# Rescheduling of the fused two-layer GNN kernel: adjacency scaling moved and single-buffered, completion of the H1 activation carried into the next trip, layer-norm apply step moved to ScalarE

A Trainium2 kernel in Tile, reviewed for correctness before it was run.

## The reference

~~~python
import numpy as np
import jax
import jax.numpy as jnp
def _softmax(x, axis=-1):
    return jax.nn.softmax(x, axis=axis)
def _gelu(x):
    return jax.nn.gelu(x, approximate=True)
def _silu(x):
    return jax.nn.silu(x)
def _sigmoid(x):
    return jax.nn.sigmoid(x)
def _layernorm(x, axis=-1, eps=1e-5):
    m = jnp.mean(x, axis=axis, keepdims=True)
    v = jnp.var(x, axis=axis, keepdims=True)
    return (x - m) / jnp.sqrt(v + eps)
def _scatter_add(tgt, idx, src, axis=0):
    return tgt.at[idx].add(src)
def _segment_sum(src, seg, n):
    return jax.ops.segment_sum(src, seg, n)
kernel_name = 'mk_adj_resnorm_d2_adj_512_2768ad'
def setup_inputs(seed: int = 0):
    np.random.seed(seed)
    _w = jnp.asarray
    def _rec_inputs():
        import jax
        import jax.numpy as jnp
        _gk = jax.random.key(seed)
        x = -0.0003929 + 0.9999 * jax.random.normal(jax.random.fold_in(_gk, 1), (128, 128, 512), jnp.float32)
        _a = jax.random.bernoulli(jax.random.fold_in(_gk, 2), 0.0625, (128, 128, 128))
        _a = jnp.logical_or(_a, jnp.swapaxes(_a, -1, -2))
        _a = jnp.logical_or(_a, jnp.eye(128, dtype=bool))
        _af = _a.astype(jnp.float32)
        _af = _af * jax.random.uniform(jax.random.fold_in(_gk, 3), (128, 128, 128), jnp.float32, 0.05, 1)
        adj = _af
        return x, adj
    x, adj = _rec_inputs()
    def _L0_gnn_setup():
        import jax, jax.numpy as jnp
        import numpy as np
        EPS = 1e-06
        key = jax.random.key(seed)
        k1, k2, k3 = jax.random.split(key, 3)
        B, N, F, O = (8, 4096, 512, 512)
        x = jax.random.normal(k1, (B, N, F), dtype=jnp.float32)
        adj = jax.random.uniform(k2, (B, N, N), dtype=jnp.float32)
        W = jax.random.normal(k3, (O, 2 * F), dtype=jnp.float32) * (1.0 / np.sqrt(2 * F))
        return {'x': x, 'adj': adj, 'W': W}
    _L0_gnn_all = _L0_gnn_setup()
    _L0_gnn_in = {k: v for k, v in _L0_gnn_all.items() if k in ('W', )}
    del _L0_gnn_all
    def _L1_gnn_setup():
        import jax, jax.numpy as jnp
        import numpy as np
        B, N, F_IN, F_HID, F_OUT = (32, 1024, 512, 512, 512)
        def _gcn_layer(x, adj, W, b):
            support = jnp.einsum('bnf,fh->bnh', x, W)
            return jnp.einsum('bnm,bmh->bnh', adj, support) + b
        key = jax.random.key(seed)
        ks = jax.random.split(key, 8)
        def xavier(k, fan_in, fan_out):
            bound = float(np.sqrt(6.0 / (fan_in + fan_out)))
            return jax.random.uniform(k, (fan_in, fan_out), jnp.float32, -bound, bound)
        return {'batch_graph': jax.random.normal(ks[0], (B, N, F_IN), jnp.float32), 'adj': jax.random.uniform(ks[1], (B, N, N), jnp.float32), 'W1': xavier(ks[2], F_IN, F_HID), 'b1': jnp.zeros((F_HID,), jnp.float32), 'W2': xavier(ks[3], F_HID, F_HID), 'b2': jnp.zeros((F_HID,), jnp.float32), 'W3': xavier(ks[4], F_HID, F_OUT), 'b3': jnp.zeros((F_OUT,), jnp.float32)}
    _L1_gnn_all = _L1_gnn_setup()
    _L1_gnn_in = {k: v for k, v in _L1_gnn_all.items() if k in ('W1', 'b1', 'W2', 'b2', 'W3', 'b3', )}
    del _L1_gnn_all
    return {
        "x": x,
        "adj": adj,
        "L0_gnn_W": _L0_gnn_in["W"],
        "L1_gnn_W1": _L1_gnn_in["W1"],
        "L1_gnn_b1": _L1_gnn_in["b1"],
        "L1_gnn_W2": _L1_gnn_in["W2"],
        "L1_gnn_b2": _L1_gnn_in["b2"],
        "L1_gnn_W3": _L1_gnn_in["W3"],
        "L1_gnn_b3": _L1_gnn_in["b3"],
    }
def reference(x, adj, L0_gnn_W, L1_gnn_W1, L1_gnn_b1, L1_gnn_W2, L1_gnn_b2, L1_gnn_W3, L1_gnn_b3):
    import jax
    import jax.numpy as jnp
    def _L0_gnn_ref(x, adj, W):
        import jax, jax.numpy as jnp
        import numpy as np
        EPS = 1e-06
        deg = jnp.sum(adj, axis=-1, keepdims=True)
        agg = jnp.einsum('bij,bjf->bif', adj, x) / jnp.maximum(deg, EPS)
        cat = jnp.concatenate([x, agg], axis=2)
        out = jnp.einsum('bnf,of->bno', cat, W)
        return jax.nn.relu(out)
    def _L1_gnn_ref(batch_graph, adj, W1, b1, W2, b2, W3, b3):
        import jax, jax.numpy as jnp
        import numpy as np
        B, N, F_IN, F_HID, F_OUT = (32, 1024, 512, 512, 512)
        def _gcn_layer(x, adj, W, b):
            support = jnp.einsum('bnf,fh->bnh', x, W)
            return jnp.einsum('bnm,bmh->bnh', adj, support) + b
        x = jax.nn.relu(_gcn_layer(batch_graph, adj, W1, b1))
        x = jax.nn.relu(_gcn_layer(x, adj, W2, b2))
        out = _gcn_layer(x, adj, W3, b3)
        return out
    x = _layernorm(x + _L0_gnn_ref(x, adj, L0_gnn_W), axis=-1)
    x = _layernorm(x + _L1_gnn_ref(x, adj, L1_gnn_W1, L1_gnn_b1, L1_gnn_W2, L1_gnn_b2, L1_gnn_W3, L1_gnn_b3), axis=-1)
    return x
~~~

## The kernel before

This version passed the check below.

~~~python
from contextlib import ExitStack
import concourse.bass as bass
import concourse.tile as tile
from concourse import mybir
from concourse._compat import with_exitstack
F32 = mybir.dt.float32
AF = mybir.ActivationFunctionType
OP = mybir.AluOpType
AX = mybir.AxisListType
P = 128
G = 4
DEG_EPS = 1e-6
LN_EPS = 1e-5
@with_exitstack
def gnn_resnorm_kernel(
    ctx: ExitStack,
    tc: tile.TileContext,
    x: bass.AP,
    xT: bass.AP,
    adj: bass.AP,
    adjT: bass.AP,
    w0T: bass.AP,
    w1: bass.AP,
    b1: bass.AP,
    w2: bass.AP,
    b2: bass.AP,
    w3: bass.AP,
    b3: bass.AP,
    out: bass.AP,
):
    nc = tc.nc
    NG, _, _, F = x.shape
    C = F // P
    H = F // 2
    assert F == 512 and x.shape[1] == P and x.shape[2] == G
    consts = ctx.enter_context(tc.tile_pool(name="consts", bufs=1))
    loads = ctx.enter_context(tc.tile_pool(name="loads", bufs=2))
    work = ctx.enter_context(tc.tile_pool(name="work", bufs=1))
    small = ctx.enter_context(tc.tile_pool(name="small", bufs=4))
    dram = ctx.enter_context(tc.tile_pool(name="dram", bufs=4, space=bass.MemoryType.DRAM))
    psum = ctx.enter_context(tc.tile_pool(name="psum", bufs=8, space=bass.MemoryType.PSUM))
    X, XT, AT, AR, AH, R = {}, {}, {}, {}, {}, {}
    XA, Y, U, G1, GA, H1, HA, S2, H2, KA, S3, OUT = ({} for _ in range(12))
    CHAIN = {}
    def pinned(ins):
        return tc.keep_in_program_order(ins)
    def add(dst, a, b, op=OP.add, engine=None):
        return (engine or nc.vector).tensor_tensor(dst, a, b, op=op)
    def weight(w, name):
        t = consts.tile([P, C, F], F32, tag=name, name=name)
        nc.sync.dma_start(t, w.rearrange("(c p) o -> p c o", p=P))
        return t
    def weight_blocks(w, name):
        b00, b01 = w[:, 0:2, 0:H], w[:, 0:2, H:F]
        b10, b11 = w[:, 2:4, 0:H], w[:, 2:4, H:F]
        t = consts.tile([P, 3, 2, H], F32, tag=f"{name}_t", name=f"{name}_t")
        t2, t3, t4 = (t[:, i] for i in range(3))
        add(t3, b11, b01, OP.subtract)
        add(b01, b01, b00, OP.subtract)
        add(t2, b11, b01, OP.subtract)
        add(t4, b10, t2, OP.subtract)
        return {1: b00, 2: b10, 3: b11, 4: t4, 5: b01, 6: t2, 7: t3}
    def data_blocks(t, name, pin=False):
        a00, a01 = t[:, 0:2, 0:2, :], t[:, 2:4, 0:2, :]
        a10, a11 = t[:, 0:2, 2:4, :], t[:, 2:4, 2:4, :]
        s = work.tile([P, 3, 2, 2, P], F32, tag="xs" if pin else "as", name=f"{name}_s", bufs=1 if pin else 2)
        s1, s2, s4 = (s[:, i] for i in range(3))
        for dst, a, b, op in (
            (s1, a10, a11, OP.add),
            (s2, s1, a00, OP.subtract),
            (a10, a00, a10, OP.subtract),
            (s4, a01, s2, OP.subtract),
        ):
            ins = add(dst, a, b, op, nc.gpsimd)
            if pin:
                pinned(ins)
        return {1: a00, 2: a01, 3: s4, 4: a11, 5: s1, 6: s2, 7: a10}
    def bias_cols(b, name):
        t = consts.tile([P, C], F32, tag=name, name=name)
        nc.sync.dma_start(t, b.rearrange("(c p) -> p c", p=P))
        return t
    def load(q):
        XT[q] = loads.tile([P, C, G, P], F32, tag="xT", name=f"xT_{q}")
        pinned(nc.sync.dma_start(XT[q], xT[q]))
        AR[q] = loads.tile([P, G, P], F32, tag="ar", name=f"ar_{q}")
        pinned(nc.sync.dma_start(AR[q], adj[q]))
        AT[q] = loads.tile([P, G, P], F32, tag="at", name=f"at_{q}", bufs=3)
        pinned(nc.sync.dma_start(AT[q], adjT[q]))
    def load_rows(q):
        X[q] = loads.tile([P, G, F], F32, tag="x", name=f"x_{q}", bufs=1)
        pinned(nc.sync.dma_start(X[q], x[q]))
    def degrees(q):
        d = small.tile([P, G], F32, tag="deg", name=f"deg_{q}")
        pinned(nc.vector.tensor_reduce(d, AR[q], axis=AX.X, op=OP.add))
        pinned(nc.vector.tensor_scalar(d, d, DEG_EPS, None, op0=OP.max))
        pinned(nc.vector.reciprocal(d, d))
        dd = dram.tile([G, P], F32, tag="dd", name=f"dd_{q}")
        pinned(nc.sync.dma_start(dd.rearrange("g i -> i g"), d))
        R[q] = loads.tile([P, G, P], F32, tag="r", name=f"r_{q}", bufs=1)
        pinned(
            nc.sync.dma_start(
                R[q], bass.AP(tensor=dd.tensor, offset=dd.offset, ap=[[0, P], [P, G], [1, P]])
            )
        )
    def normalized(q):
        AH[q] = loads.tile([P, G, P], F32, tag="ah", name=f"ah_{q}")
        pinned(nc.vector.tensor_tensor(AH[q], AT[q], R[q], op=OP.mult))
    neg_half = consts.tile([P, 2], F32, tag="neg_half", name="neg_half")
    nc.vector.memset(neg_half, -0.5)
    wb_raw = weight(w0T[F : 2 * F], "wb")
    load(0)
    wa_raw = weight(w0T[0:F], "wa")
    wb_sb = weight_blocks(wb_raw, "wb")
    XA[0] = data_blocks(XT[0], "x_0", pin=True)
    wa_sb = weight_blocks(wa_raw, "wa")
    degrees(0)
    load_rows(0)
    w1_raw = weight(w1, "w1")
    b1_sb = bias_cols(b1, "b1")
    w2_raw = weight(w2, "w2")
    b2_sb = bias_cols(b2, "b2")
    w3_raw = weight(w3, "w3")
    b3_sb = consts.tile([P, F], F32, tag="b3", name="b3")
    nc.sync.dma_start(b3_sb, bass.AP(tensor=b3.tensor, offset=b3.offset, ap=[[0, P], [1, F]]))
    normalized(0)
    w1_sb = weight_blocks(w1_raw, "w1")
    w2_sb = weight_blocks(w2_raw, "w2")
    w3_sb = weight_blocks(w3_raw, "w3")
    def bank(name):
        return psum.tile([P, 2, H], F32, tag="ps", name=name)
    def copied(p, name):
        t = work.tile([P, 2, H], F32, tag="s", name=name, bufs=6)
        nc.scalar.copy(t, p)
        return t
    def product(p, a, b, k, start, transposed):
        for o in range(2):
            for c in range(2):
                if transposed:
                    lhsT, rhs = b[k][:, c, o * P : (o + 1) * P], a[k][:, c].rearrange("p g n -> p (g n)")
                else:
                    lhsT, rhs = a[k][:, c, o, :], b[k][:, c, :]
                nc.tensor.matmul(
                    p[:, o, :], lhsT, rhs, start=start and o == 0 and c == 0, stop=c == 1, skip_group_check=True
                )
    def aggregate(p, q, m, n):
        for j in range(2):
            g = 2 * m + j
            nc.tensor.matmul(
                p[:, j, :], AH[q][:, g, :], Y[q][:, g, n * H : (n + 1) * H],
                start=False, stop=True, skip_group_check=True,
            )
    def wino_a(key, a, b, c00, c11, transposed=False, inner=None):
        py, pz, px = bank(f"{key}_y"), bank(f"{key}_z"), bank(f"{key}_x")
        product(py, a, b, 1, True, transposed)
        s1 = copied(py, f"{key}_s1")
        product(pz, a, b, 5, True, transposed)
        product(py, a, b, 6, False, transposed)
        s2 = copied(py, f"{key}_s2")
        product(px, a, b, 2, True, transposed)
        if inner is not None:
            add(s2, s2, pz)
            inner(px, 0, 0)
        c00(s1, px)
        product(py, a, b, 7, False, transposed)
        s3 = copied(py, f"{key}_s3")
        if inner is None:
            c11(s3, pz)
        CHAIN[key] = py, pz, s2, s3
    def wino_b(key, a, b, c10, c01, c11=None, transposed=False, inner=None):
        py, pz, s2, s3 = CHAIN.pop(key)
        if inner is not None:
            inner(pz, 1, 1)
            c11(s3, pz)
        product(py, a, b, 4, False, transposed)
        if inner is not None:
            inner(py, 1, 0)
        c10(py)
        if inner is not None:
            pv = bank(f"{key}_v")
            product(pv, a, b, 3, True, transposed)
            inner(pv, 0, 1)
            c01(s2, pv)
        else:
            product(pz, a, b, 3, False, transposed)
            c01(s2, pz)
    def rows(t, m, n):
        return t[:, 2 * m : 2 * m + 2, n * H : (n + 1) * H]
    def cols(t, m, n):
        return t[:, 2 * n : 2 * n + 2, 2 * m : 2 * m + 2, :]
    def sums_to(t, m, n):
        return lambda s, p: add(rows(t, m, n), p, s)
    def layernorm(t, gs, name, store=None):
        k = len(gs)
        mv = small.tile([P, k, 2], F32, tag="mv", name=f"mv_{name}")
        for i, g in enumerate(gs):
            st = small.tile([P, 6], F32, tag="st", name=f"st_{name}_{i}")
            nc.vector.bn_stats(st, t[:, g, :])
            nc.vector.bn_aggr(mv[:, i, :], st)
        rstd = small.tile([P, 2, k], F32, tag="rstd", name=f"rstd_{name}")
        nc.gpsimd.tensor_scalar(rstd[:, 0, :], mv[:, :, 1], LN_EPS, None, op0=OP.add)
        nc.gpsimd.tensor_tensor(rstd[:, 1, :], rstd[:, 0, :], neg_half[:, 0:k], op=OP.pow)
        for i, g in enumerate(gs):
            nc.vector.tensor_scalar(
                t[:, g, :], t[:, g, :], mv[:, i, 0:1], rstd[:, 1, i : i + 1], op0=OP.subtract, op1=OP.mult
            )
    def seg_y_a(q):
        Y[q] = work.tile([P, G, F], F32, tag="row", name=f"y_{q}", bufs=2)
        wino_a(f"y_{q}", XA[q], wb_sb, sums_to(Y[q], 0, 0), sums_to(Y[q], 1, 1))
    def seg_y_b(q):
        wino_b(
            f"y_{q}", XA[q], wb_sb, lambda p: nc.scalar.copy(rows(Y[q], 1, 0), p), sums_to(Y[q], 0, 1)
        )
    def residual(q, m, n):
        def f(s, p):
            u = rows(U[q], m, n)
            add(u, p, s)
            nc.vector.scalar_tensor_tensor(u, u, 0.0, rows(X[q], m, n), op0=OP.max, op1=OP.add)
        return f
    def seg_l0_a(q):
        U[q] = work.tile([P, G, F], F32, tag="u", name=f"u_{q}", bufs=2)
        wino_a(
            f"l0_{q}", XA[q], wa_sb, residual(q, 0, 0), None,
            inner=lambda p, m, n: aggregate(p, q, m, n),
        )
    def seg_l0_b(q):
        wino_b(
            f"l0_{q}", XA[q], wa_sb,
            lambda p: nc.vector.scalar_tensor_tensor(
                rows(U[q], 1, 0), p, 0.0, rows(X[q], 1, 0), op0=OP.max, op1=OP.add
            ),
            residual(q, 0, 1),
            residual(q, 1, 1),
            inner=lambda p, m, n: aggregate(p, q, m, n),
        )
        for m in range(2):
            layernorm(U[q], (2 * m, 2 * m + 1), f"0_{q}_{m}")
    def seg_g1(q, gs):
        if gs[0] == 0:
            G1[q] = work.tile([P, C, G, P], F32, tag="T", name=f"g1_{q}", bufs=2)
        for g in gs:
            p = bank(f"g1_{q}_{g}").rearrange("p a (b n) -> p (a b) n", n=P)
            for c in range(C):
                nc.tensor.matmul(p[:, c, :], U[q][:, g, c * P : (c + 1) * P], AT[q][:, g, :], start=True, stop=True)
            nc.scalar.copy(G1[q][:, :, g, :], p)
        if gs[-1] == G - 1:
            GA[q] = data_blocks(G1[q], f"g1_{q}")
    def with_b3(q):
        for g in range(G):
            pinned(add(U[q][:, g, :], U[q][:, g, :], b3_sb, OP.add, nc.gpsimd))
    def relu_cols(q, c, m0, m1):
        t = H1[q][:, c, 2 * m0 : 2 * m1, :]
        nc.scalar.activation(t, t, AF.Relu, bias=b1_sb[:, c : c + 1])
    def sums_cols(q, m, n):
        def f(s, p):
            add(cols(H1[q], m, n), p.rearrange("p o (g n) -> p o g n", n=P), s.rearrange("p o (g n) -> p o g n", n=P))
            if (m, n) == (0, 0):
                relu_cols(q, 0, 0, 1)
                relu_cols(q, 1, 0, 1)
            if (m, n) == (0, 1):
                relu_cols(q, 2, 0, 2)
                relu_cols(q, 3, 0, 2)
        return f
    def seg_h1_a(q):
        H1[q] = work.tile([P, C, G, P], F32, tag="T", name=f"h1_{q}", bufs=2)
        wino_a(f"h1_{q}", GA[q], w1_sb, sums_cols(q, 0, 0), sums_cols(q, 1, 1), transposed=True)
    def seg_h1_b(q):
        def c10(p):
            for o in range(2):
                nc.scalar.activation(
                    H1[q][:, o, 2:4, :], p[:, o, :].rearrange("p (g n) -> p g n", n=P), AF.Relu, bias=b1_sb[:, o : o + 1]
                )
        wino_b(f"h1_{q}", GA[q], w1_sb, c10, sums_cols(q, 0, 1), transposed=True)
        HA[q] = data_blocks(H1[q], f"h1_{q}")
    def seg_s2_a(q):
        S2[q] = work.tile([P, G, F], F32, tag="row", name=f"s2_{q}", bufs=2)
        wino_a(f"s2_{q}", HA[q], w2_sb, sums_to(S2[q], 0, 0), sums_to(S2[q], 1, 1))
    def seg_s2_b(q):
        wino_b(
            f"s2_{q}", HA[q], w2_sb, lambda p: nc.scalar.copy(rows(S2[q], 1, 0), p), sums_to(S2[q], 0, 1)
        )
    def seg_h2(q):
        H2[q] = work.tile([P, C, G, P], F32, tag="T", name=f"h2_{q}", bufs=2)
        for o in range(C):
            p = bank(f"h2_{q}_{o}").rearrange("p a (b n) -> p (a b) n", n=P)
            for g in range(G):
                nc.tensor.matmul(p[:, g, :], S2[q][:, g, o * P : (o + 1) * P], AT[q][:, g, :], start=True, stop=True)
            nc.scalar.activation(H2[q][:, o], p, AF.Relu, bias=b2_sb[:, o : o + 1])
        KA[q] = data_blocks(H2[q], f"h2_{q}")
    def seg_s3_a(q):
        S3[q] = work.tile([P, G, F], F32, tag="row", name=f"s3_{q}", bufs=2)
        wino_a(f"s3_{q}", KA[q], w3_sb, sums_to(S3[q], 0, 0), sums_to(S3[q], 1, 1))
    def seg_s3_b(q):
        wino_b(
            f"s3_{q}", KA[q], w3_sb, lambda p: nc.scalar.copy(rows(S3[q], 1, 0), p), sums_to(S3[q], 0, 1)
        )
    def seg_last(q, gs):
        o = work.tile([P, 2, F], F32, tag="o", name=f"o_{q}_{gs[0]}", bufs=3)
        for i, g in enumerate(gs):
            p = bank(f"o_{q}_{g}").rearrange("p a n -> p (a n)")
            nc.tensor.matmul(p, AT[q][:, g, :], S3[q][:, g, :], start=True, stop=True)
            nc.vector.tensor_tensor(o[:, i, :], p, U[q][:, g, :], op=OP.add)
        layernorm(o, (0, 1), f"1_{q}_{gs[0]}")
        nc.sync.dma_start(out[q][:, gs[0] : gs[0] + 2, :], o)
    for t in range(NG + 1):
        new, old, more = t < NG, t >= 1, t + 1 < NG
        if more:
            load(t + 1)
        if new:
            seg_y_a(t)
        if old:
            seg_s2_a(t - 1)
            with_b3(t - 1)
        if new:
            seg_y_b(t)
        if old:
            seg_s2_b(t - 1)
        if new:
            seg_l0_a(t)
        if old:
            seg_h2(t - 1)
        if new:
            seg_l0_b(t)
        if old:
            seg_s3_a(t - 1)
        if more:
            load_rows(t + 1)
            degrees(t + 1)
        if new:
            seg_g1(t, (0, 1))
        if old:
            seg_s3_b(t - 1)
        if new:
            seg_g1(t, (2, 3))
        if old:
            seg_last(t - 1, (0, 1))
        if new:
            seg_h1_a(t)
        if old:
            seg_last(t - 1, (2, 3))
        if more:
            XA[t + 1] = data_blocks(XT[t + 1], f"x_{t + 1}", pin=True)
            normalized(t + 1)
        if new:
            seg_h1_b(t)
def kernel(**inputs):
    import numpy as np
    import concourse.bacc as bacc
    from concourse.bass_utils import run_bass_kernel_spmd
    def host(name, axes=None):
        a = np.asarray(inputs[name])
        return np.ascontiguousarray(a if axes is None else a.transpose(axes))
    B, N, F = 128, 128, 512
    NG, C = B // G, F // P
    x = np.asarray(inputs["x"]).reshape(NG, G, N, F)
    adj = np.asarray(inputs["adj"]).reshape(NG, G, N, N)
    arrays = {
        "in_x_dram": np.ascontiguousarray(x.transpose(0, 2, 1, 3)),
        "in_xT_dram": np.ascontiguousarray(x.reshape(NG, G, N, C, P).transpose(0, 4, 3, 1, 2)),
        "in_adj_dram": np.ascontiguousarray(adj.transpose(0, 2, 1, 3)),
        "in_adjT_dram": np.ascontiguousarray(adj.transpose(0, 3, 1, 2)),
        "in_w0T_dram": host("L0_gnn_W", (1, 0)),
        "in_w1_dram": host("L1_gnn_W1"),
        "in_b1_dram": host("L1_gnn_b1"),
        "in_w2_dram": host("L1_gnn_W2"),
        "in_b2_dram": host("L1_gnn_b2"),
        "in_w3_dram": host("L1_gnn_W3"),
        "in_b3_dram": host("L1_gnn_b3"),
    }
    nc = bacc.Bacc("TRN2", target_bir_lowering=False, num_devices=1)
    args = [
        nc.dram_tensor(name, a.shape, mybir.dt.from_np(a.dtype), kind="ExternalInput").ap()
        for name, a in arrays.items()
    ]
    args.append(nc.dram_tensor("out_0_dram", (NG, N, G, F), F32, kind="ExternalOutput").ap())
    with tile.TileContext(nc) as tc:
        gnn_resnorm_kernel(tc, *args)
    r = run_bass_kernel_spmd(nc, [arrays], core_ids=[0])
    out = r.results[0]["out_0_dram"]
    return np.ascontiguousarray(out.transpose(0, 2, 1, 3)).reshape(B, N, F)
~~~

## The change

The change rebalances the engines across trip boundaries. The scaled adjacency `AH` is now built in the trip that consumes it, just before `seg_l0_a`, so one buffer replaces two. The last quarter of the H1 ReLU and the H1 operand combinations move into the next trip, behind the first PSUM copy of the Y product, so ScalarE does not wait at the end of a trip. Layer norm's subtract-and-scale becomes one ScalarE Identity activation with per-partition scale `rstd` and bias `-mean * rstd`, which relieves VectorE.

~~~diff
--- before.py
+++ after.py
@@ -102,9 +102,9 @@
                 R[q], bass.AP(tensor=dd.tensor, offset=dd.offset, ap=[[0, P], [P, G], [1, P]])
             )
         )
     def normalized(q):
-        AH[q] = loads.tile([P, G, P], F32, tag="ah", name=f"ah_{q}")
+        AH[q] = loads.tile([P, G, P], F32, tag="ah", name=f"ah_{q}", bufs=1)
         pinned(nc.vector.tensor_tensor(AH[q], AT[q], R[q], op=OP.mult))
     neg_half = consts.tile([P, 2], F32, tag="neg_half", name="neg_half")
     nc.vector.memset(neg_half, -0.5)
     wb_raw = weight(w0T[F : 2 * F], "wb")
@@ -121,9 +121,8 @@
     b2_sb = bias_cols(b2, "b2")
     w3_raw = weight(w3, "w3")
     b3_sb = consts.tile([P, F], F32, tag="b3", name="b3")
     nc.sync.dma_start(b3_sb, bass.AP(tensor=b3.tensor, offset=b3.offset, ap=[[0, P], [1, F]]))
-    normalized(0)
     w1_sb = weight_blocks(w1_raw, "w1")
     w2_sb = weight_blocks(w2_raw, "w2")
     w3_sb = weight_blocks(w3_raw, "w3")
     def bank(name):
@@ -148,12 +147,14 @@
             nc.tensor.matmul(
                 p[:, j, :], AH[q][:, g, :], Y[q][:, g, n * H : (n + 1) * H],
                 start=False, stop=True, skip_group_check=True,
             )
-    def wino_a(key, a, b, c00, c11, transposed=False, inner=None):
+    def wino_a(key, a, b, c00, c11, transposed=False, inner=None, after_s1=None):
         py, pz, px = bank(f"{key}_y"), bank(f"{key}_z"), bank(f"{key}_x")
         product(py, a, b, 1, True, transposed)
         s1 = copied(py, f"{key}_s1")
+        if after_s1 is not None:
+            after_s1()
         product(pz, a, b, 5, True, transposed)
         product(py, a, b, 6, False, transposed)
         s2 = copied(py, f"{key}_s2")
         product(px, a, b, 2, True, transposed)
@@ -195,18 +196,23 @@
         for i, g in enumerate(gs):
             st = small.tile([P, 6], F32, tag="st", name=f"st_{name}_{i}")
             nc.vector.bn_stats(st, t[:, g, :])
             nc.vector.bn_aggr(mv[:, i, :], st)
-        rstd = small.tile([P, 2, k], F32, tag="rstd", name=f"rstd_{name}")
+        rstd = small.tile([P, 3, k], F32, tag="rstd", name=f"rstd_{name}")
         nc.gpsimd.tensor_scalar(rstd[:, 0, :], mv[:, :, 1], LN_EPS, None, op0=OP.add)
         nc.gpsimd.tensor_tensor(rstd[:, 1, :], rstd[:, 0, :], neg_half[:, 0:k], op=OP.pow)
+        nc.gpsimd.tensor_scalar(rstd[:, 0, :], mv[:, :, 0], -1.0, None, op0=OP.mult)
+        nc.gpsimd.tensor_tensor(rstd[:, 2, :], rstd[:, 0, :], rstd[:, 1, :], op=OP.mult)
         for i, g in enumerate(gs):
-            nc.vector.tensor_scalar(
-                t[:, g, :], t[:, g, :], mv[:, i, 0:1], rstd[:, 1, i : i + 1], op0=OP.subtract, op1=OP.mult
+            nc.scalar.activation(
+                t[:, g, :], t[:, g, :], AF.Identity, bias=rstd[:, 2, i : i + 1], scale=rstd[:, 1, i : i + 1]
             )
     def seg_y_a(q):
         Y[q] = work.tile([P, G, F], F32, tag="row", name=f"y_{q}", bufs=2)
-        wino_a(f"y_{q}", XA[q], wb_sb, sums_to(Y[q], 0, 0), sums_to(Y[q], 1, 1))
+        wino_a(
+            f"y_{q}", XA[q], wb_sb, sums_to(Y[q], 0, 0), sums_to(Y[q], 1, 1),
+            after_s1=(lambda: finish_h1(q - 1)) if q >= 1 else None,
+        )
     def seg_y_b(q):
         wino_b(
             f"y_{q}", XA[q], wb_sb, lambda p: nc.scalar.copy(rows(Y[q], 1, 0), p), sums_to(Y[q], 0, 1)
         )
@@ -248,18 +254,18 @@
         for g in range(G):
             pinned(add(U[q][:, g, :], U[q][:, g, :], b3_sb, OP.add, nc.gpsimd))
     def relu_cols(q, c, m0, m1):
         t = H1[q][:, c, 2 * m0 : 2 * m1, :]
-        nc.scalar.activation(t, t, AF.Relu, bias=b1_sb[:, c : c + 1])
+        return nc.scalar.activation(t, t, AF.Relu, bias=b1_sb[:, c : c + 1])
     def sums_cols(q, m, n):
         def f(s, p):
             add(cols(H1[q], m, n), p.rearrange("p o (g n) -> p o g n", n=P), s.rearrange("p o (g n) -> p o g n", n=P))
             if (m, n) == (0, 0):
                 relu_cols(q, 0, 0, 1)
                 relu_cols(q, 1, 0, 1)
-            if (m, n) == (0, 1):
-                relu_cols(q, 2, 0, 2)
-                relu_cols(q, 3, 0, 2)
+            if (m, n) == (1, 1):
+                relu_cols(q, 2, 1, 2)
+                relu_cols(q, 3, 1, 2)
         return f
     def seg_h1_a(q):
         H1[q] = work.tile([P, C, G, P], F32, tag="T", name=f"h1_{q}", bufs=2)
         wino_a(f"h1_{q}", GA[q], w1_sb, sums_cols(q, 0, 0), sums_cols(q, 1, 1), transposed=True)
@@ -269,8 +275,11 @@
                 nc.scalar.activation(
                     H1[q][:, o, 2:4, :], p[:, o, :].rearrange("p (g n) -> p g n", n=P), AF.Relu, bias=b1_sb[:, o : o + 1]
                 )
         wino_b(f"h1_{q}", GA[q], w1_sb, c10, sums_cols(q, 0, 1), transposed=True)
+    def finish_h1(q):
+        pinned(relu_cols(q, 2, 0, 1))
+        pinned(relu_cols(q, 3, 0, 1))
         HA[q] = data_blocks(H1[q], f"h1_{q}")
     def seg_s2_a(q):
         S2[q] = work.tile([P, G, F], F32, tag="row", name=f"s2_{q}", bufs=2)
         wino_a(f"s2_{q}", HA[q], w2_sb, sums_to(S2[q], 0, 0), sums_to(S2[q], 1, 1))
@@ -306,13 +315,16 @@
         if more:
             load(t + 1)
         if new:
             seg_y_a(t)
+        else:
+            finish_h1(t - 1)
         if old:
             seg_s2_a(t - 1)
             with_b3(t - 1)
         if new:
             seg_y_b(t)
+            normalized(t)
         if old:
             seg_s2_b(t - 1)
         if new:
             seg_l0_a(t)
@@ -338,9 +350,8 @@
         if old:
             seg_last(t - 1, (2, 3))
         if more:
             XA[t + 1] = data_blocks(XT[t + 1], f"x_{t + 1}", pin=True)
-            normalized(t + 1)
         if new:
             seg_h1_b(t)
 def kernel(**inputs):
     import numpy as np
~~~

## The check

The check is the build for the chip, then a run in the instruction-level simulator with its race detector on. The run must end, and the outputs must be finite and agree with the reference within bounds. The ways it can end:

A. it passes
B. a data race: two accesses to the same memory (SBUF, PSUM or DRAM) that nothing orders, a PSUM bank conflict among them
C. a semaphore race: a wait that different increments can meet, or an increment or clear that is not ordered with a wait and can change what the wait sees
D. deadlock or hang: instructions wait on each other for ever, whether the build finds the cycle, the simulator stops, or the run times out
E. NaN or inf turns up in an output or on the way
F. wrong values: finite, but they differ from the reference by more than the check allows
G. a read of memory that was never written or still holds another tile's data, or an access out of bounds
H. the build refuses the kernel: no space, an operand or instruction that the hardware rules do not allow, or a check of the builder such as low-precision accumulation
I. the chip stops the program with an error

## The review, before the run

**Slots, the riskiest area.** Tile orders the accesses, so the main question is whether each tag's live tiles fit its `bufs` in program order.

- `ah`, now `bufs=1`: `AH[t]` is first written by `normalized(t)`, after `seg_y_b(t)`. Its last reads are the `aggregate` matmuls of `seg_l0_b(t)`. `AH[t+1]` is written one trip later, so one slot is enough.
- `r`, `bufs=1`: `degrees(t+1)` refills it in trip t after `seg_s3_a(t-1)`. Its only reader, `normalized(t)`, now stands earlier in that same trip. Had the move gone past `degrees(t+1)`, the pinned DMA would wait on a later instruction, but it does not.
- `at`, `bufs=3`: at `load(t+1)` the live tiles are t-1 and t. `AT[t-2]` ended in `seg_last(t-2)`, in trip t-1.
- `T`, `bufs=2`: the first-write order in a trip is H2[t-1], G1[t], H1[t]. H1[t-1] now finishes inside `seg_y_a(t)` and is last read in `seg_s2_b(t-1)`, before H2[t-1]. H2[t-1] ends at `seg_s3_b`, before H1[t]. There are never more than two.
- `as`, `bufs=2`: the order is h1[t-1], h2[t-1], g1[t]. The g1[t-1] scratch ended in `seg_h1_b(t-1)`, and h1[t-1] ends before h2[t-1] is needed.
- `row`, `u`, `s` and `xs` keep their order and lifetimes.
- PSUM, 8 banks: the Y and S2 chains peak at five, as before. The delayed ReLUs work in SBUF and hold no bank.

**Pinned order.** VectorE's pinned sequence is still degrees(0), normalized(0), degrees(1), normalized(1), and so on. The new ScalarE pins are the two `relu_cols` in `finish_h1`. They depend on the `sums_cols(q, 0, 1)` add issued in `seg_h1_b`, one trip earlier. Every pin and every slot wait points backwards in program order, so no cycle forms. `relu_cols` now returns its instruction, which `pinned` needs.

**H1 coverage.** `cols(t, m, n)` addresses chunks 2n..2n+1 and groups 2m..2m+1.

- (0,0) gets ReLU on chunks 0 and 1, groups 0:2.
- `c10` writes chunks 0 and 1, groups 2:4, with ReLU fused.
- (1,1) now calls `relu_cols(q, 2, 1, 2)` and `(q, 3, 1, 2)`: chunks 2 and 3, groups 2:4.
- `finish_h1` does chunks 2 and 3, groups 0:2, after the (0,1) add.

Each quarter gets bias and ReLU once. `data_blocks` follows in `finish_h1`, and Tile orders it after the ReLUs through the H1 tile.

**Trip edges.** For 1 ≤ t < NG, `after_s1` runs `finish_h1(t-1)`. At t = NG, the `else` branch does. At t = 0 neither does. `HA[t-1]` is therefore set before `seg_s2_a(t-1)` every time. `normalized(0)` left the preamble and runs in trip 0 before its reader.

**Layer norm.** Row 1 of `rstd` is `(var+eps)^-0.5`. Row 0 is then reused for `-mean`, and row 2 is `-mean * rstd`. The overwrite of row 0 follows its read by the pow on the same engine, tracked by Tile. Identity computes `rstd * x - mean * rstd`, the same formula. The Trainium skill's page "ScalarE: Activation LUTs" allows scale and bias as `[128,1]` operands, joined in one fused multiply-add, and budgets Identity at 1 ULP. The row mean is not expected to be large against the spread, so fp32 cancellation is harmless. The in-place form matches the existing ReLU. The store of `o` and the readers of `U` depend on the activation's write.

**Space and operands.** `ah` gives back 2 KiB per partition, while the `rstd` tile grows from 16 to 24 bytes per partition. The new GpSimd operations touch only SBUF. `mv[:, :, 0]` has the same shape and stride as the `mv[:, :, 1]` already used.

**Least trusted place.** It is `finish_h1`, pinned on ScalarE across the trip boundary together with the single `ah` slot. Both close under the counts above.

A 89%, B 2%, C 1%, D 4%, E 0.5%, F 1.5%, G 0.5%, H 1.3%, I 0.2%

Forecast: A

## The result

The version passed the check. It also gave the right result on a Trainium2 chip.

## An earlier try

An earlier version of this change was refused by the build:

~~~text
ValueError: I-251: Engine Pool is invalid for TensorScalarPtr instruction. Must be DVE. A scalar_tensor_tensor runs only on the Vector engine (DVE), and the compiler refuses the program. Use nc.vector.scalar_tensor_tensor
  line 386, in kernel: gnn_resnorm_kernel(tc, *args)
  line 333, in gnn_resnorm_kernel: seg_l0_b(t)
  line 241, in seg_l0_b: layernorm(U[q], (2 * m, 2 * m + 1), f"0_{q}_{m}")
  line 203, in layernorm: nc.gpsimd.scalar_tensor_tensor(rstd[:, 2, :], mv[:, :, 0], -1.0, rstd[:, 1, :], op0=OP.mult, op1=OP.mult)
~~~

From that version to this one:

~~~diff
--- before.py
+++ after.py
@@ -200,7 +200,8 @@
         rstd = small.tile([P, 3, k], F32, tag="rstd", name=f"rstd_{name}")
         nc.gpsimd.tensor_scalar(rstd[:, 0, :], mv[:, :, 1], LN_EPS, None, op0=OP.add)
         nc.gpsimd.tensor_tensor(rstd[:, 1, :], rstd[:, 0, :], neg_half[:, 0:k], op=OP.pow)
-        nc.gpsimd.scalar_tensor_tensor(rstd[:, 2, :], mv[:, :, 0], -1.0, rstd[:, 1, :], op0=OP.mult, op1=OP.mult)
+        nc.gpsimd.tensor_scalar(rstd[:, 0, :], mv[:, :, 0], -1.0, None, op0=OP.mult)
+        nc.gpsimd.tensor_tensor(rstd[:, 2, :], rstd[:, 0, :], rstd[:, 1, :], op=OP.mult)
         for i, g in enumerate(gs):
             nc.scalar.activation(
                 t[:, g, :], t[:, g, :], AF.Identity, bias=rstd[:, 2, i : i + 1], scale=rstd[:, 1, i : i + 1]
~~~

## Which parts matter

Each of these was run through the same check:

- the change without its part at lines 106 to 125 (from `AH[q] = loads.tile([P, G, P], F32, tag="ah", name=f"ah_{q}")`) of the kernel before: passed the check

## Why

The version passed the check and was right on a Trainium2 chip. The reasons below come from the code. One partial version and one earlier try were run; every other slip named here is not run.

**Single `ah` slot.** `normalized(t)` now follows `seg_y_b(t)`. The tile it writes is read only by the `aggregate` matmuls of `seg_l0_a(t)` and `seg_l0_b(t)`. The next write is `normalized(t+1)`, one trip later, so its wait for the slot is on matmuls that stand before it in code order.

The partial version left out lines 106 to 125: `ah` kept two slots, and `normalized(0)` stayed in the preamble besides the new call in trip 0. It passed too. So neither the single slot nor the removal of the preamble call is needed for a pass. Moving `normalized(t)` behind `seg_l0_a(t)` would have failed while tracing, because `aggregate` looks up `AH[q]` (not run).

**Single `r` slot.** `R[t+1]` is written by the pinned DMA in `degrees(t+1)`, after `seg_s3_a(t-1)` in trip t. The only reader of `R[t]`, `normalized(t)`, stands earlier in that trip. VectorE's pinned order remains degrees(0), normalized(0), degrees(1), normalized(1).

**Carried H1 work.** Each quarter of H1 gets bias and ReLU once:
- the (0,0) add is followed by chunks 0 and 1, groups 0:2;
- `c10` fuses chunks 0 and 1, groups 2:4;
- the (1,1) add is followed by `relu_cols(q, 2, 1, 2)` and `relu_cols(q, 3, 1, 2)`;
- `finish_h1` does chunks 2 and 3, groups 0:2, after the (0,1) add of `seg_h1_b`.

`data_blocks` follows the last two, and Tile orders it through the H1 tile. `HA[t-1]` is set before `seg_s2_a(t-1)` in every trip from t = 1 on: through `after_s1` for 1 ≤ t < NG, and through the `else` at t = NG. Without that `else`, `HA[NG-1]` would be a missing key at build time (not run).

Dropping the new (1,1) calls would leave one quarter without ReLU and give wrong values (not run). A second ReLU on a finished quarter, placed before `data_blocks` rewrites part of H1 in place, would not show, because `b1` is `jnp.zeros` in these inputs and ReLU of a ReLU changes nothing. The check therefore says little about where the bias is added.

**Slots of `T`.** H1[t-1] is last read in `seg_s2_b(t-1)`, before `seg_h2(t-1)` first writes H2[t-1]. G1[t] and then H1[t] follow, and H2[t-1] ends in `seg_s3_b(t-1)` before `seg_h1_a(t)`. At most two are live.

**Layer norm.** Identity computes `rstd * x + (-mean * rstd)`. Row 0 of `rstd` is reused for `-mean` only after the pow has read it; Tile tracks that. The Trainium skill's page "ScalarE: Activation LUTs" says scale and bias may be per-partition operands applied with a single rounding.

The earlier try shows which operation on this path was illegal. `nc.gpsimd.scalar_tensor_tensor` was refused with "Engine Pool is invalid for TensorScalarPtr instruction. Must be DVE." The accepted form is a `tensor_scalar` and a `tensor_tensor`, the two kinds GpSimd already ran for `rstd`.

**Not settled.** No run removed the H1 move or the ScalarE layer norm alone. No timing is shown, and the margin of the comparison is not shown.

## On a chip

The chip run was right for this input. In general a simulator pass does not show that ScalarE holds the right table: the Trainium skill's page "ScalarE: Activation LUTs" says a function missing from the active set gives wrong values without a fault, though a compiler pass normally loads the set, and cheap functions such as relu, copy and identity are in every set.

## The review in hindsight

The forecast was right. Two steps decided it. One was the list of live tiles per tag, which placed the last reader of `R[t]` and of `AH[t]` before the next writer. The other was the four-quarter account of H1, together with both trip edges of `finish_h1`.

One link was thin. "The new GpSimd operations touch only SBUF" and the note on the stride of `mv[:, :, 0]` do not show that GpSimd may run those instructions, and the earlier try was refused on exactly that point. The lines just above would have gone most of the way: the kernel that passed already calls `nc.gpsimd.tensor_scalar` and `nc.gpsimd.tensor_tensor` on small SBUF tiles of this kind, so only the operation and the operands differ.

The PSUM line counts only the Y and S2 chains. The two banks held by the `l0` chain while `seg_h2` takes up to four come to six, still under eight and untouched by the change.

## What to carry to other kernels

When work is carried into the next trip, list the regions it must cover and check the first and last trip apart, since the carry needs its own path there. When a buffer count falls to one, check that the last reader of one tile stands before the first writer of the next in code order. When arithmetic moves to another engine, check that the engine runs that very instruction: here the build refused `scalar_tensor_tensor` on GpSimd and accepted the same product as a `tensor_scalar` and a `tensor_tensor`.
